# A change to a kernel

A Trainium2 kernel in raw Bass. Each change is traced through the code before it is run; then its result is given, and at the end why.

## The inputs

From the reference program:

~~~python
kernel_name = 'mk_gnn_resnorm_d2_gnn_r32_732ed7'
~~~

The reference program's inputs, by name, type and shape:

~~~text
x: float32 [50000, 128]
src: int32 [25000]
dst: int32 [25000]
edge_attr_128: float32 [25000, 128]
edge_weight1: float32 [25000, 1]
L0_gnn_W1: float32 [2, 128, 128]
L0_gnn_root1: float32 [128, 128]
L0_gnn_b1: float32 [128]
L0_gnn_W2: float32 [2, 128, 128]
L0_gnn_root2: float32 [128, 128]
L0_gnn_b2: float32 [128]
L1_gnn_u: float32 [64, 128]
L1_gnn_W1a: float32 [256, 256]
L1_gnn_b1a: float32 [256]
L1_gnn_W1b: float32 [256, 128]
L1_gnn_b1b: float32 [128]
L1_gnn_W2a: float32 [384, 256]
L1_gnn_b2a: float32 [256]
L1_gnn_W2b: float32 [256, 128]
L1_gnn_b2b: float32 [128]
~~~

## The kernel

This version passes the check below. Parts that the changes do not touch are left out, as marked.

~~~python
from contextlib import ExitStack
import concourse.bass as bass
from concourse import mybir
from concourse.bass import IndirectOffsetOnAxis
ALU = mybir.AluOpType
ACT = mybir.ActivationFunctionType
F32 = mybir.dt.float32
F32R = mybir.dt.float32r
BF16 = mybir.dt.bfloat16
I32 = mybir.dt.int32
AX = mybir.AxisListType
P = 128
D = 128
H = 256
U = 4
# ... lines 16 to 21 stand in the diff
NO_COLUMN = -0.5
WIDTHS = (176, 168, 168)
OFFSETS = (0, 176, 344)
W = len(WIDTHS)
WIDE = max(WIDTHS)
EPS = 1e-5
UNROLL = 8
LEAD = 24
WINDOW_GROUPS = 4
AHEAD = 2
LATE_NODE = 1 << 20
class Group:
    def __init__(self, i, c, count, size, rows, on=True):
        self.i, self.c, self.count, self.size, self.rows, self.on = i, c, count, size, rows, on
        self.static = isinstance(i, int)
    @property
    def number(self):
        return self.i * UNROLL + self.c
    def real(self):
        return self.on and (not self.static or 0 <= self.number < self.count)
    def last(self):
        return self.static and self.number == self.count - 1
    def back(self, n):
        return Group(self.i, self.c - n, self.count, self.size, self.rows, self.on)
    def slot(self, slots):
        return self.c % slots
    def turn(self, slots):
        return self.i * (UNROLL // slots) + self.c // slots
    def follows(self, n):
        return not self.static or self.number >= n
    def done(self, per_group):
        return self.number * per_group + per_group
    def landed(self, per_group, slots):
        return self.turn(slots) * per_group + per_group
# ... lines 56 to 61 left out
def build(nc, x, src, dst, edge_attr, edge_weight, W1, root1, b1, W2, root2, b2,
# ... lines 63 to 72 left out
    SUMMED = E + P
# ... lines 74 to 79 left out
    def run_steps(eng, lag, tail, step, edges=True, nodes=True):
        def at(i, c):
            step(Group(i, c, G, EDGES, E, edges), Group(i, c - lag, G, NODES, N, nodes))
        for c in range(LEAD):
            at(0, c)
        with eng.Fori(LEAD // UNROLL, LOOP_END // UNROLL) as i:
            for c in range(UNROLL):
                at(i, c)
        for c in range(LOOP_END, G + lag + tail):
            at(0, c)
    ctx = ExitStack()
    with ctx:
        def sb(name, shape, dt=F32):
            return ctx.enter_context(nc.sbuf_tensor(name, shape, dt))
        def pb(name, shape, dt=F32):
            return ctx.enter_context(nc.psum_tensor(name, shape, dt))
        def sem(name):
            return nc.alloc_semaphore(name=name)
        def sems(name, n):
            return [sem(f"{name}{k}") for k in range(n)]
# ... lines 100 to 103 left out
        ident = sb("ident", [P, P])
# ... lines 105 to 156 left out
        rel_all = sb("rel_all", [P, BOUNDS])
        w1 = sb("w1", [P, 2, D])
        w2 = sb("w2", [P, 2, D])
        r1 = sb("r1", [P, D])
        r2 = sb("r2", [P, D])
        w1a = sb("w1a", [P, 2, H])
        w1b = sb("w1b", [P, 2, D])
        w2a = sb("w2a", [P, 3, H])
        w2b = sb("w2b", [P, 2, D])
        w1_hi, w1_lo = sb("w1_hi", [P, 2, D], F32R), sb("w1_lo", [P, 2, D], F32R)
        r1_hi, r1_lo = sb("r1_hi", [P, D], F32R), sb("r1_lo", [P, D], F32R)
        w1a_hi, w1a_lo = sb("w1a_hi", [P, 2, H], F32R), sb("w1a_lo", [P, 2, H], F32R)
        w2a_hi, w2a_lo = sb("w2a_hi", [P, 2, H], F32R), sb("w2a_lo", [P, 2, H], F32R)
        b1_col = sb("b1_col", [P, 1])
        b2_col = sb("b2_col", [P, 1])
        one = sb("one", [1, 1])
        b1b_bc = sb("b1b_bc", [P, D])
        b2b_bc = sb("b2b_bc", [P, D])
        b1a_col = sb("b1a_col", [P, 2])
        b2a_col = sb("b2a_col", [P, 2])
        c2_col = sb("c2_col", [P, 2])
# ... lines 178 to 184 stand in the diff
        mess1 = mess_rows[:, :].rearrange("p (k v f) -> p k v f", k=4, v=V)
        mess = mess_rows[:, 0:4 * V * D].rearrange("p (k v f) -> p k v f", k=4, v=V)
        edgeT_hi, edgeT_lo = sb("edgeT_hi", [P, 2, V * EDGES], F32R), sb("edgeT_lo", [P, 2, V * EDGES], F32R)
        edge_hid = sb("edge_hid", [P, 2, 2, EDGES])
        node_in = sb("node_in", [P, 8, U, D])
        window_rows = sb("window_rows", [P, 4 * U * ROW])
        window1 = window_rows[:, :].rearrange("p (k u f) -> p k u f", k=4, u=U)
        window = window_rows[:, 0:4 * U * D].rearrange("p (k u f) -> p k u f", k=4, u=U)
        window_hi, window_lo = sb("window_hi", [P, 2, U, D], F32R), sb("window_lo", [P, 2, U, D], F32R)
        onehot = sb("onehot", [P, 2, W * 2 * P])
        onehot_r = sb("onehot_r", [P, 2, W * WIDE], F32R)
        b1b_mean = sb("b1b_mean", [P, 4, V, D])
        nodeT_hi, nodeT_lo = sb("nodeT_hi", [P, 2, NODES], F32R), sb("nodeT_lo", [P, 2, NODES], F32R)
        aggT_hi, aggT_lo = sb("aggT_hi", [P, 2, NODES], F32R), sb("aggT_lo", [P, 2, NODES], F32R)
        x1T = sb("x1T", [P, 2, NODES])
        node_hid = sb("node_hid", [P, 2, 2, NODES])
        rowsT_hi, rowsT_lo = edgeT_hi[:, :, 0:EDGES], edgeT_hi[:, :, EDGES:2 * EDGES]
        xT = node_hid[:, :, :, :].rearrange("p k m n -> p (k m) n")
        val = sb("val", [P, 4, U, D])
        done = sb("done", [P, 4, U, D])
        stats = sb("stats", [P, 4, U, 6])
# ... lines 206 to 209 left out
        banks = pb("banks", [P, 8, NODES])
        bank = [banks[:, k, :] for k in range(8)]
        def tiles(b):
            return b[:, :].rearrange("p (u f) -> p u f", u=U)
        def at_group(t, g):
            return t[:, bass.ds(g.number, 1), :].rearrange("p a v -> p (a v)")
# ... lines 216 to 223 left out
        class ConvEdges:
            def __init__(self, name, table, w, out_rows, buffer, w_hi=None, w_lo=None):
# ... lines 226 to 229 left out
                self.s_got = sems(name + "_rows_gathered", 4)
                self.s_put = sems(name + "_messages_stored", 4)
                self.s_T = sem(name + "_rows_transposed")
                self.s_xT = sem(name + "_rowsT_copied")
                self.s_mm = sem(name + "_products")
# ... lines 235 to 239 left out
            def transposes(self, pe, g):
                if g.real():
                    if g.follows(1):
                        pe.wait_ge(self.s_xT if self.w_hi is None else self.s_xL, g.back(1).done(1))
                    pe.wait_ge(self.s_got[g.slot(4)], g.landed(16 * V, 4))
                    for v in range(V):
                        mm = pe.transpose(bank[0][:, v * P:(v + 1) * P], erows[:, g.slot(8), v, :], ident[:, :])
                    mm.then_inc(self.s_T, 1)
            def products(self, pe, g):
                if g.real():
                    pe.wait_ge(self.s_xT if self.w_hi is None else self.s_xL, g.done(1))
                    if g.follows(2):
                        pe.wait_ge(self.s_ms, g.back(2).done(1))
                    for v in range(V):
                        both = bank[1 + g.slot(2)][:, v * 2 * D:(v + 1) * 2 * D]
                        if self.w_hi is None:
                            mm = pe.matmul(both, rowsT[:, g.slot(2), v * P:(v + 1) * P],
# ... lines 257 to 261 left out
                    mm.then_inc(self.s_mm, 1)
            def copy_T(self, act, g):
                if g.real():
                    if g.follows(2):
                        act.wait_ge(self.s_mm, g.back(2).done(1))
                    act.wait_ge(self.s_T, g.done(1))
                    act.activation((rowsT if self.w_hi is None else rowsT_hi)[:, g.slot(2), :], bank[0][:, 0:EDGES],
                                   ACT.Copy).then_inc(self.s_xT, 1)
            def low_T(self, dve, g):
                if g.real():
                    if g.follows(2):
                        dve.wait_ge(self.s_mm, g.back(2).done(1))
                    dve.wait_ge(self.s_xT, g.done(1))
                    dve.tensor_tensor(rowsT_lo[:, g.slot(2), :], bank[0][:, 0:EDGES], rowsT_hi[:, g.slot(2), :],
                                      ALU.subtract).then_inc(self.s_xL, 1)
            def first_part(self, act, g, weights):
                if g.real():
                    if g.follows(2):
                        act.wait_ge(self.s_ms, g.back(2).done(1))
                    act.wait_ge(self.s_mm, g.done(1))
                    for v in range(V):
                        a = act.activation(part0[:, g.slot(2), v, :], bank[1 + g.slot(2)][:, v * 2 * D:v * 2 * D + D], ACT.Copy,
                                           scale=at_group(weights, g)[:, v:v + 1])
                    a.then_inc(self.s_t0, 1)
            def mixed(self, dve, g, weights):
                if g.real():
                    if g.follows(4):
                        dve.wait_ge(self.s_put[g.slot(4)], g.back(4).landed(16, 4))
# ... lines 290 to 305 left out
        def gather_rows(pool, g, top, table, s_idx, s_got, s_T):
            if g.real():
                if g.follows(8):
                    pool.wait_ge(s_T, g.back(8).done(1))
                if g.follows(4):
                    pool.wait_ge(s_got[g.slot(4)], g.back(4).landed(16 * V, 4))
                pool.wait_ge(s_idx, g.done(1))
                pool.sem_inc(s_gathers, 1)
                for v in range(V):
                    pool.indirect_dma_start(erows[:, g.slot(8), v, :], None, table,
                                            IndirectOffsetOnAxis(ap=src_now[:, g.slot(8), v:v + 1], axis=0),
                                            bounds_check=top, oob_is_err=False).then_inc(s_got[g.slot(4)], 16)
        def store_messages(sp, g, out_rows, buffer, s_ms, s_put):
            if g.real():
                at = sp.snap(g.base()) if not g.static else g.base()
                sp.wait_ge(s_ms, g.done(1))
                old = (EDGES - NEW_IN_LAST) // V if g.last() else 0
                sp.dma_start(out_rows[bass.ds(at, EDGES), :].rearrange("(p v) f -> p v f", v=V)[old:P, :, :],
                             buffer[old:P, g.slot(4), :, :]).then_inc(s_put[g.slot(4)], 16)
        def finished(eng, *signals):
            for s in signals:
                eng.wait_ge(s, G)
        def edge_group(n):
            return Group(0, n, G, EDGES, E)
# ... lines 330 to 334 left out
        def all_stored(sp, s_put, slots):
            for n in range(G - slots, G):
                g = Group(0, n, G, NODES, N)
                sp.wait_ge(s_put[g.slot(slots)], g.landed(16, slots))
        regs = [ctx.enter_context(nc.sync.register(name=f"window_start{t}")) for t in range(W * WINDOW_GROUPS)]
        def load_windows(sp, n, table, buffer, s_win, s_free, s_put):
            if n.real():
                if s_put is not None and n.c % WINDOW_GROUPS == 0:
                    sp.load(regs, start_row[0:1, bass.ds(n.number * W, W * WINDOW_GROUPS)])
                if n.follows(4):
                    sp.wait_ge(s_free, n.back(4).done(1))
                if s_put is None:
                    for t in range(U):
                        at = n.base() + (SUMMED + t * P)
                        at = sp.snap(at) if not n.static else at
                        sp.dma_start(buffer[:, n.slot(4), t, :], table[bass.ds(at, P), :]).then_inc(s_win[n.slot(4)], 16)
                else:
                    needed = [n.back(-AHEAD)] if not n.static or n.number else [n.back(-k) for k in range(AHEAD + 1)]
                    for g in needed:
                        if g.real():
                            sp.wait_ge(s_put[g.slot(4)], g.landed(16, 4))
                    for t in range(W):
                        at = sp.snap(regs[(n.c % WINDOW_GROUPS) * W + t], min_val=0, max_val=SUMMED - P)
                        sp.dma_start(buffer[:, n.slot(4), t, :], table[bass.ds(at, P), :]).then_inc(s_win[n.slot(4)], 16)
        def windows(joined):
            return (W, OFFSETS, WIDTHS) if joined else (U, [t * P for t in range(U)], [P] * U)
        def four_nodes(table, at):
            return table[bass.ds(at, NODES), :].rearrange("(p u) f -> p u f", u=U)
        def tile_nodes(table, at):
            return table[bass.ds(at, NODES), :].rearrange("(u p) f -> p u f", p=P)
        def load_nodes(sp, n, table, view, s_in, s_used, placed=False):
            if n.real():
                at = n.place() if placed else n.base()
                at = sp.snap(at) if not n.static else at
                if n.follows(4):
                    sp.wait_ge(s_used, n.back(4).done(1))
                sp.dma_start(node_in[:, n.slot(8), :, :], view(table, at)).then_inc(s_in[n.slot(4)], 16)
        def store_nodes(sp, n, table, view, buffer, s_ready, s_put, placed=False):
            if n.real():
                at = n.place() if placed else n.base()
                at = sp.snap(at) if not n.static else at
                sp.wait_ge(s_ready, n.done(1))
                if n.last() and not placed:
                    sp.wait_ge(s_put[n.back(1).slot(4)], n.back(1).landed(16, 4))
                sp.dma_start(view(table, at), buffer[:, n.slot(4), :, :]).then_inc(s_put[n.slot(4)], 16)
        def make_onehot(dve, n, iota, s_ag, out, joined):
            if n.follows(2):
                dve.wait_ge(s_ag, n.back(2).done(1))
            count, width = iota.shape[1], iota.shape[2]
            rel = rel_all[:, bass.ds(n.number * W, W)] if joined else node_col[:, :].to_broadcast([P, U])
# ... lines 385 to 390 left out
        class Norm:
            def __init__(self, name, values, s_v):
# ... lines 393 to 398 left out
                self.s_y = sem(name + "_normed")
# ... lines 400 to 420 left out
            def scales(self, dve, n):
                if n.real():
                    k = n.slot(4)
                    dve.wait_ge(self.s_sd, n.done(1))
                    if n.follows(4):
                        dve.wait_ge(self.s_y, n.back(4).done(1))
# ... lines 427 to 430 left out
            def apply(self, act, n, s_put):
                if n.real():
                    k = n.slot(4)
                    if n.follows(4):
                        act.wait_ge(s_put[k], n.back(4).landed(16, 4))
# ... lines 436 to 438 left out
                    a.then_inc(self.s_y, 1)
# ... lines 440 to 442 left out
        def low_windows(dve, n, buffer, joined):
            count = windows(joined)[0]
            return dve.tensor_tensor(window_lo[:, n.slot(2), 0:count, :], buffer[:, n.slot(4), 0:count, 0:D],
                                     window_hi[:, n.slot(2), 0:count, :], ALU.subtract)
# ... lines 447 to 449 left out
        def sum_messages(table):
# ... lines 451 to 454 left out
            def node_group(number, first):
                with nc.Block() as block:
                    @block.sync
                    def _(sp):
                        sp.dma_start(edges, table[0:P, 0:D]).then_inc(s_in, 16)
                        sp.dma_start(ends[:, 0:2], messages[0][0:P, DEST - 1:ROW]).then_inc(s_in, 16)
                        with sp.Fori(1, EDGE_TILES) as k:
                            at = sp.snap(k * P)
                            sp.wait_ge(s_mm_all, k)
                            sp.dma_start(edges, table[bass.ds(at, P), 0:D]).then_inc(s_in, 16)
                            sp.dma_start(ends[:, 0:2], messages[0][bass.ds(at, P), DEST - 1:ROW]).then_inc(s_in, 16)
# ... lines 466 to 477 left out
                    def _(dve):
                        dve.memset(scratch[:, D:D + 1], 1.0)
                        dve.memset(total, 0.0).then_inc(s_sum, 1)
                        with dve.Fori(0, EDGE_TILES) as k:
                            dve.wait_ge(s_in, k * 32 + 32)
                            dve.tensor_tensor(rel, ends[:, 1:2].to_broadcast([P, U]), tile_starts[:, bass.ds(number * U, U)],
                                              ALU.subtract).then_inc(s_rl, 1)
# ... lines 485 to 509 left out
        def first_phase():
            e = ConvEdges("conv1", x, w1, messages[0], mess1, w1_hi, w1_lo)
            s_x = sems("nodes1_x_loaded", 4)
            s_win = sems("nodes1_windows_loaded", 4)
            s_T = sem("nodes1_x_transposed")
            s_xT = sem("nodes1_xT_and_high_copied")
            s_wh = sem("nodes1_window_nodes_and_high_ready")
            s_lo = sem("nodes1_xT_low_windows_low_onehot_ready")
            s_ag = sem("nodes1_root_and_means")
# ... lines 519 to 523 left out
            s_px1 = sems("nodes1_x1_stored", 4)
            s_pz = sems("nodes1_z_stored", 4)
            x1, z = val, done
            LAG = 8
            def sync(sp, edges, nodes):
                joined = edges and nodes
                def step(g, n):
                    e.store(sp, g.back(3))
                    load_nodes(sp, n.back(-3), x, four_nodes, s_x, s_T)
                    load_windows(sp, n.back(-2), messages[0], window1, s_win, s_ag, e.s_put if joined else None)
# ... lines 534 to 539 left out
            def gpsimd(pool, edges, nodes):
                top = pool.to_reg(N - 1)
                def step(g, n):
# ... lines 543 to 546 left out
                    if n.real():
                        if n.follows(2):
                            pool.wait_ge(s_ag, n.back(2).done(1))
                        pool.wait_ge(s_win[n.slot(4)], n.landed(16 * windows(edges and nodes)[0], 4))
                        pool.tensor_tensor(rel_all[:, bass.ds(n.number * W, W)], window1[:, n.slot(4), 0:W, DEST],
                                           starts[:, bass.ds(n.number * W, W)], ALU.subtract)
                        high_windows(pool, n, window1, edges and nodes).then_inc(s_wh, 1)
                run_steps(pool, LAG, 0, step, edges, nodes)
            def tensor(pe, edges, nodes):
                def step(g, n):
                    if n.real():
                        if n.follows(1):
                            pe.wait_ge(s_xT, n.back(1).done(1))
                        pe.wait_ge(s_x[n.slot(4)], n.landed(16, 4))
                        for u in range(U):
                            mm = pe.transpose(tiles(bank[3])[:, u, :], node_in[:, n.slot(8), u, :], ident[:, :])
# ... lines 563 to 567 left out
                    if n1.real():
# ... lines 569 to 577 left out
                        for t in range(count):
                            at, nq = offsets[t] // U, widths[t] // U
                            for part in (window_hi, window_lo):
                                mm = pe.matmul(columns[:, :, at:at + nq], part[:, n1.slot(2), t, :], hot[:, t, :, 0:nq],
                                               start=False, stop=(t == count - 1 and part is window_lo))
                        mm.then_inc(s_ag, 1)
                    e.products(pe, g.back(1))
                    n2 = n.back(2)
                    if n2.real():
# ... lines 587 to 589 left out
                        for u in range(U):
                            mm = pe.transpose(tiles(bank[6])[:, u, :], x1T[:, n2.slot(2), u * P:(u + 1) * P], ident[:, :])
# ... lines 592 to 596 left out
            def scalar(act, edges, nodes):
                joined = edges and nodes
                def step(g, n):
# ... lines 600 to 603 left out
                    if n3.real():
                        if n3.follows(4):
                            act.wait_ge(s_px1[n3.slot(4)], n3.back(4).landed(16, 4))
                        act.wait_ge(s_T1, n3.done(1))
                        act.activation(x1[:, n3.slot(4), :, :], tiles(bank[6]), ACT.Copy).then_inc(s_x1, 1)
                    if n.real():
                        if n.follows(2):
                            act.wait_ge(s_ag, n.back(2).done(1))
# ... lines 612 to 614 left out
                        act.activation(nodeT_hi[:, n.slot(2), :], bank[3][:, :], ACT.Copy)
                        act.activation(xT[:, n.slot(4), :], bank[3][:, :], ACT.Copy).then_inc(s_xT, 1)
                    e.copy_T(act, g)
                    n1 = n.back(1)
                    if n1.real():
                        if n1.follows(2):
                            act.wait_ge(s_r2, n1.back(2).done(1))
                        act.wait_ge(s_ag, n1.done(1))
# ... lines 623 to 627 left out
            def vector(dve, edges, nodes):
# ... lines 629 to 631 left out
                def step(g, n):
# ... lines 633 to 638 left out
                    if n3.real():
                        if n3.follows(4):
                            dve.wait_ge(s_pz[n3.slot(4)], n3.back(4).landed(16, 4))
                        dve.wait_ge(s_r2, n3.done(1))
                        dve.scalar_tensor_tensor(out=in_order(z[:, n3.slot(4), :, :]), in0=tiles(bank[7]), scalar=b2_col[:, :],
# ... lines 644 to 647 left out
                    if n.real():
                        iota, count = (node_iota_u, W) if joined else (tile_iota_u, U)
                        dve.wait_ge(s_wh, n.done(1))
                        make_onehot(dve, n, every_window(iota[:, :, :].rearrange("p u q -> p (u q)"), count), s_ag, onehot_r, joined)
                        low_windows(dve, n, window1, joined)
                        dve.wait_ge(s_xT, n.done(1))
                        dve.tensor_tensor(nodeT_lo[:, n.slot(2), :], xT[:, n.slot(4), :], nodeT_hi[:, n.slot(2), :], ALU.subtract).then_inc(s_lo, 1)
                run_steps(dve, LAG, 3, step, edges, nodes)
            signals = Signals()
            signals.e, signals.s_ag, signals.s_x1T, signals.s_x1, signals.s_z, signals.s_px1, signals.s_pz = e, s_ag, s_x1T, s_x1, s_z, s_px1, s_pz
            return Programs(sync, gpsimd, tensor, scalar, vector), signals
        def second_phase(first):
            e = ConvEdges("conv2", x1_tab, w2, messages[1], mess)
            s_x = sems("nodes2_z_loaded", 4)
            s_win = sems("nodes2_windows_loaded", 4)
            s_oh = sem("nodes2_onehot_ready")
            s_ag = sem("nodes2_means")
            s_put = sems("nodes2_y_stored", 4)
            norm = Norm("nodes2", [tiles(bank[4 + k]) for k in range(4)], s_ag)
            LAG = 10
            def sync(sp, edges, nodes):
                joined = edges and nodes
                def step(g, n):
                    load_windows(sp, n.back(-3), messages[1], window, s_win, s_ag, e.s_put if joined else None)
# ... lines 672 to 675 left out
            def gpsimd(pool, edges, nodes):
                top = pool.to_reg(N - 1)
                if edges and nodes:
                    finished(pool, first.e.s_T)
                    all_stored(pool, first.s_px1, 4)
                if edges:
                    fetch_sources(pool, edge_group(0), e.s_idx, e.s_T)
                    e.gather(pool, edge_group(0), top)
                    e.gather(pool, edge_group(1), top)
                run_steps(pool, LAG, 0, lambda g, n: e.gather(pool, g.back(-2), top), edges, nodes)
            def tensor(pe, edges, nodes):
                joined = edges and nodes
                if joined:
                    finished(pe, first.e.s_xL, first.e.s_ms, first.s_x1T, first.s_x1, first.s_z)
                def step(g, n):
                    e.transposes(pe, g)
                    if n.real():
                        pe.wait_ge(s_win[n.slot(4)], n.landed(16 * windows(joined)[0], 4))
                        pe.wait_ge(s_oh, n.done(1))
                        if n.follows(4):
                            pe.wait_ge(norm.s_y, n.back(4).done(1))
                        sums = bank[4 + n.slot(4)]
                        pe.wait_ge(s_x[n.slot(4)], n.landed(16, 4))
                        for u in range(U):
                            pe.matmul(tiles(sums)[:, u, :], node_in[:, n.slot(8), u, :], ident[:, :],
                                      start=(u == 0), stop=False, is_transpose=True)
                        pairs = [(t, u, 2 * t + u - t) for t in range(W) for u in (t, t + 1)] if joined else [(t, t, t) for t in range(U)]
                        for t, u, k in pairs:
                            mm = pe.matmul(tiles(sums)[:, u, :], onehot[:, n.slot(2), k * P:(k + 1) * P], window[:, n.slot(4), t, :],
                                           start=False, stop=((t, u, k) == pairs[-1]))
                        mm.then_inc(s_ag, 1)
                    e.products(pe, g.back(1))
                run_steps(pe, LAG, 0, step, edges, nodes)
            def scalar(act, edges, nodes):
                joined = edges and nodes
                if joined:
                    finished(act, first.e.s_mm, first.e.s_ms, first.s_z)
                    all_stored(act, first.s_pz, 4)
                def step(g, n):
# ... lines 715 to 718 left out
                    load_nodes(act, n.back(-3), z_tab, four_nodes, s_x, s_ag, placed=True)
                    store_nodes(act, n.back(4), y_tab, four_nodes, done, norm.s_y, s_put, placed=True)
                run_steps(act, LAG, 4, step, edges, nodes)
                if nodes:
                    all_stored(act, s_put, 4)
            def vector(dve, edges, nodes):
                joined = edges and nodes
                if joined:
                    finished(dve, first.s_ag)
                def step(g, n):
                    if n.real():
                        make_onehot(dve, n, two_tiles_iota[:, :, :] if joined else every_window(node_iota[:, :], U), s_ag, onehot,
                                    joined).then_inc(s_oh, 1)
                    n1 = n.back(1)
                    if n1.real():
                        norm.moments(dve, n1)
                    e.mixed(dve, g.back(2), u_mean if joined else u_all)
                    norm.scales(dve, n.back(2))
                run_steps(dve, LAG, 2, step, edges, nodes)
            signals = Signals()
            signals.e, signals.s_ag, signals.s_y, signals.s_put = e, s_ag, norm.s_y, s_put
            return Programs(sync, gpsimd, tensor, scalar, vector), signals
# ... lines 741 to 751 stand in the diff
            s_ms = sem("mlp1_messages_ready")
            s_x = sems("nodes3_y_loaded", 4)
            s_win = sems("nodes3_windows_loaded", 4)
            s_put = sems("nodes3_out_stored", 4)
            s_T = sem("nodes3_y_transposed")
            s_hi = sem("nodes3_yT_high_ready")
            s_lo = sem("nodes3_yT_low_ready")
            s_xb = sem("nodes3_y_plus_bias")
            s_wh = sem("nodes3_windows_high_ready")
            s_wl = sem("nodes3_windows_low_and_onehot_ready")
            s_bm = sem("mlp1_bias_means_ready")
            s_ag = sem("nodes3_means")
            s_ah = sem("nodes3_meansT_high_ready")
            s_al = sem("nodes3_meansT_low_ready")
            s_h = sem("nodes3_hidden_products")
            s_hr = sem("nodes3_hidden_ready")
            s_o = sem("nodes3_output_products")
            norm = Norm("nodes3", [val[:, k, :, :] for k in range(4)], sem("nodes3_value_ready"))
            LAG = 9
            def sync(sp, edges, nodes):
                joined = edges and nodes
# ... lines 773 to 782 stand in the diff
                    if joined and n.static and n.number == -3:
                        finished(sp, second.s_ag)
                        all_stored(sp, second.s_put, 4)
                    load_nodes(sp, n.back(-3), y_tab, four_nodes, s_x, s_T, placed=True)
                    load_windows(sp, n.back(-2), messages[2], window, s_win, s_ag, s_eput if joined else None)
                    store_nodes(sp, n.back(5), out, tile_nodes, done, norm.s_y, s_put)
                if edges:
                    load_attr(edge_group(0))
                run_steps(sp, LAG, 5, step, edges, nodes)
                if edges:
                    all_stored(sp, s_eput, 4)
                if nodes:
                    all_stored(sp, s_put, 4)
            def gpsimd(pool, edges, nodes):
                top = pool.to_reg(NODE_GROUPS * NODES - 1)
                def gather(g):
                    fetch_sources(pool, g.back(-1), s_idx, s_eT, src_y)
                    gather_rows(pool, g, top, y_tab, s_idx, s_got, s_eT)
                def step(g, n):
                    gather(g.back(-2))
                    if n.real():
# ... lines 804 to 814 stand in the diff
                        pool.wait_ge(s_T, n.done(1))
                        pool.tensor_tensor(node_in[:, n.slot(8), :, :], node_in[:, n.slot(8), :, :],
                                           b2b_bc[:, :].unsqueeze(1).to_broadcast([P, U, D]), ALU.add).then_inc(s_xb, 1)
                        if not edges:
                            high_windows(pool, n, window, False).then_inc(s_wh, 1)
                if edges and nodes:
                    finished(pool, second.e.s_T)
                    all_stored(pool, second.s_put, 4)
                if edges:
                    pool.wait_ge(s_y_rows, 1)
                    fetch_sources(pool, edge_group(0), s_idx, s_eT, src_y)
                    gather(edge_group(0))
                    gather(edge_group(1))
                run_steps(pool, LAG, 0, step, edges, nodes)
            def tensor(pe, edges, nodes):
                joined = edges and nodes
                if joined:
                    finished(pe, second.e.s_xT, second.e.s_ms, second.s_y)
                def step(g, n):
# ... lines 834 to 845 stand in the diff
                            pe.wait_ge(s_lo, n.back(1).done(1))
                        pe.wait_ge(s_x[n.slot(4)], n.landed(16, 4))
                        for u in range(U):
                            mm = pe.transpose(tiles(bank[3])[:, u, :], node_in[:, n.slot(8), u, :], ident[:, :])
# ... lines 850 to 855 stand in the diff
                        k = g1.slot(2)
                        for m in range(2):
                            mm = split_product(pe, bank[1][:, m * EDGES:(m + 1) * EDGES], [
                                (w1a_hi[:, 1, m * P:(m + 1) * P], w1a_lo[:, 1, m * P:(m + 1) * P], edgeT_hi[:, k, 0:EDGES], edgeT_lo[:, k, 0:EDGES]),
                                (w1a_hi[:, 0, m * P:(m + 1) * P], w1a_lo[:, 0, m * P:(m + 1) * P], edgeT_hi[:, k, EDGES:2 * EDGES], edgeT_lo[:, k, EDGES:2 * EDGES]),
                            ])
                        mm.then_inc(s_eH, 1)
                    if n.real():
                        pe.wait_ge(s_wl, n.done(1))
                        if n.follows(1):
                            pe.wait_ge(s_al, n.back(1).done(1))
                        count, offsets, widths = windows(joined)
                        hot = onehot_r[:, n.slot(2), 0:count * widths[0]].rearrange("p (t q) -> p t q", t=count)
                        for t in range(count):
                            at, width = offsets[t], widths[t]
                            for part in (window_hi, window_lo):
                                mm = pe.matmul(bank[4][:, at:at + width], part[:, n.slot(2), t, :], hot[:, t, 0:width],
                                               start=(part is window_hi), stop=(part is window_lo))
                        mm.then_inc(s_ag, 1)
                    g2 = g.back(2)
                    if g2.real():
                        pe.wait_ge(s_er, g2.done(1))
# ... lines 878 to 888 left out
                            if n1.follows(1):
                                pe.wait_ge(s_hr, n1.number * 2 - 1 + m)
                            split_product(pe, bank[5 + m][:, :], [
                                (w2a_hi[:, 0, m * P:(m + 1) * P], w2a_lo[:, 0, m * P:(m + 1) * P], nodeT_hi[:, k, :], nodeT_lo[:, k, :]),
                                (w2a_hi[:, 1, m * P:(m + 1) * P], w2a_lo[:, 1, m * P:(m + 1) * P], aggT_hi[:, k, :], aggT_lo[:, k, :]),
                            ]).then_inc(s_h, 1)
                    n2 = n.back(2)
                    if n2.real():
                        pe.wait_ge(s_hr, n2.done(2))
                        if n2.follows(1):
                            pe.wait_ge(norm.s_v, n2.back(1).done(1))
                        for u in range(U):
                            pe.matmul(tiles(bank[7])[:, u, :], node_hid[:, n2.slot(2), 0, u * P:(u + 1) * P], w2b[:, 0, :], start=True, stop=False)
                            mm = pe.matmul(tiles(bank[7])[:, u, :], node_hid[:, n2.slot(2), 1, u * P:(u + 1) * P], w2b[:, 1, :], start=False, stop=True)
                        mm.then_inc(s_o, 1)
                run_steps(pe, LAG, 2, step, edges, nodes)
            def scalar(act, edges, nodes):
                joined = edges and nodes
                if joined:
                    all_stored(act, second.s_put, 4)
                def step(g, n):
                    if g.real():
# ... lines 911 to 917 stand in the diff
                        act.wait_ge(s_T, n.done(1))
                        act.activation(nodeT_hi[:, n.slot(2), :], bank[3][:, :], ACT.Copy).then_inc(s_hi, 1)
                    norm.deviation(act, n.back(3))
                    g1 = g.back(1)
                    if g1.real():
                        if g1.follows(2):
                            act.wait_ge(s_eo, g1.back(2).done(1))
                        act.wait_ge(s_eH, g1.done(1))
                        for m in range(2):
                            a = act.activation(edge_hid[:, g1.slot(2), m, :], bank[1][:, m * EDGES:(m + 1) * EDGES], ACT.Relu, bias=b1a_col[:, m:m + 1])
                        a.then_inc(s_er, 1)
                    if n.real():
                        act.wait_ge(s_ag, n.done(1))
                        act.activation(aggT_hi[:, n.slot(2), :], bank[4][:, :], ACT.Copy).then_inc(s_ah, 1)
                    norm.apply(act, n.back(4), s_put)
                    n1 = n.back(1)
                    if n1.real():
                        if n1.follows(2):
                            act.wait_ge(s_o, n1.back(2).done(1))
                        for m in range(2):
                            act.wait_ge(s_h, n1.number * 2 + (m + 1))
                            act.activation(node_hid[:, n1.slot(2), m, :], bank[5 + m][:, :], ACT.Relu, bias=c2_col[:, m:m + 1]).then_inc(s_hr, 1)
                run_steps(act, LAG, 4, step, edges, nodes)
# ... lines 941 to 949 stand in the diff
                                    joined)
                        dve.wait_ge(s_wh, n.done(1))
                        low_windows(dve, n, window, joined).then_inc(s_wl, 1)
                    if g.real():
# ... lines 954 to 960 stand in the diff
                        dve.wait_ge(s_hi, n.done(1))
                        dve.tensor_tensor(nodeT_lo[:, n.slot(2), :], bank[3][:, :], nodeT_hi[:, n.slot(2), :], ALU.subtract).then_inc(s_lo, 1)
                    n3 = n.back(3)
                    if n3.real():
                        if n3.follows(4):
                            dve.wait_ge(norm.s_y, n3.back(4).done(1))
                        dve.wait_ge(s_xb, n3.done(1))
                        dve.wait_ge(s_o, n3.done(1))
                        dve.tensor_tensor(val[:, n3.slot(4), :, :], tiles(bank[7]), node_in[:, n3.slot(8), :, :], ALU.add).then_inc(norm.s_v, 1)
                    norm.moments(dve, n3)
                    if n.real():
                        dve.wait_ge(s_ah, n.done(1))
                        dve.tensor_tensor(aggT_lo[:, n.slot(2), :], bank[4][:, :], aggT_hi[:, n.slot(2), :], ALU.subtract).then_inc(s_al, 1)
                    g2 = g.back(2)
                    if g2.real():
                        if g2.follows(4):
                            dve.wait_ge(s_eput[g2.slot(4)], g2.back(4).landed(16, 4))
                        dve.wait_ge(s_eo, g2.done(1))
                        if joined:
                            dve.wait_ge(s_bm, g2.done(1))
                            for v in range(V):
# ... lines 982 to 992 left out
        second, second_signals = second_phase(first_signals)
# ... lines 994 to 1014 left out
        with nc.Block() as block:
            @block.sync
            def _(sp):
                sp.wait_ge(s_fill, 2)
                full = dst[EDGES - HALO:EDGES - HALO + 1]
                rows_of = bass.AP(full.tensor, full.offset, [[EDGES, FULL - 1], [1, SPAN]])
# ... lines 1021 to 1032 left out
            def _(act):
# ... lines 1034 to 1049 left out
                act.activation(u_all[:, :, :].rearrange("p g v -> p v g"), by_tile[:, 1, :, :], ACT.Copy)
                act.activation(omu_all[:, :, :].rearrange("p g v -> p v g"), by_tile[:, 1, :, :], ACT.Copy,
                               scale=-1.0, bias=1.0).then_inc(s_ll, 1)
                act.wait_ge(s_w, 16 * WEIGHTS)
                act.activation(w1_hi[:, :, :], w1[:, :, :], ACT.Copy)
                act.activation(r1_hi[:, :], r1[:, :], ACT.Copy)
                act.activation(w1a_hi[:, :, :], w1a[:, :, :], ACT.Copy)
                act.activation(w2a_hi[:, :, :], w2a[:, 0:2, :], ACT.Copy).then_inc(s_whi, 1)
            @block.gpsimd
            def _(pool):
                pool.memset(dst_i[:, 0:HALO], -1).then_inc(s_fill, 1)
                pool.memset(dst_i[:, SPAN - HALO:SPAN], LATE_NODE).then_inc(s_fill, 1)
                pool.memset(ident[:, :], 0.0).then_inc(s_c0, 1)
# ... lines 1063 to 1070 left out
                pool.affine_select(out=ident[:, :], in_=ident[:, :], compare_op=ALU.not_equal, fill=1.0,
# ... lines 1072 to 1081 left out
                for t in range(W):
                    at = OFFSETS[t] - t * P
                    pool.iota(two_tiles_iota[:, t, at:at + WIDTHS[t]], [[1, WIDTHS[t]]], base=0, channel_multiplier=0,
# ... lines 1085 to 1090 left out
                fetch_sources(pool, edge_group(0), first_signals.e.s_idx, first_signals.e.s_T)
                for n in range(EARLY - 1):
                    first_signals.e.gather(pool, edge_group(n), top)
                gather_rows(pool, edge_group(EARLY - 1), top, x, first_signals.e.s_idx, first_signals.e.s_got,
                            first_signals.e.s_T)
            @block.tensor
            def _(pe):
# ... lines 1098 to 1107 left out
                for v in range(V):
                    pe.transpose(bank[2][:, v * G:(v + 1) * G], src_f[:, v:EDGES:V], ident[0:G, 0:G])
                pe.wait_ge(s_u, 32)
                for v in range(V):
                    mm = pe.transpose(bank[2][:, (V + v) * G:(V + v + 1) * G], u_n[:, v:EDGES:V], ident[0:G, 0:G])
                mm.then_inc(s_pr, 1)
                pe.wait_ge(s_op, FIRST_ROWS_COUNTED)
                for k in range(W):
                    mm = pe.matmul(bank[7][0:1, k * BP:(k + 1) * BP], first_col[:, k:k + 1], ident[0:BP, 0:BP], start=True, stop=True)
# ... lines 1117 to 1124 left out
            def _(dve):
# ... lines 1126 to 1144 left out
                dve.scalar_tensor_tensor(out=chosen[:, :], in0=starts[0:G, :], scalar=heads[:, 0:1], in1=beyond[:, :],
                                         op0=ALU.is_gt, op1=ALU.subtract).then_inc(s_op, 1)
# ... lines 1147 to 1171 left out
                dve.tensor_tensor(over[:, :], first_row[:, W - 1:NT:W], limit[:, :], ALU.subtract).then_inc(s_st, 1)
                dve.tensor_tensor(tile_edges[:, 0:NT - 1], first_row[:, 1:NT], first_row[:, 0:NT - 1], ALU.subtract).then_inc(s_st, 1)
                dve.tensor_scalar(tile_edges[:, NT - 1:NT], first_row[:, NT - 1:NT], -1.0, float(E), ALU.mult, ALU.add).then_inc(s_st, 1)
                dve.wait_ge(s_st, 13)
                dve.tensor_tensor(tile_edges[:, NT - W - 1:NT - W], first_row[:, NT:NT + 1], first_row[:, NT - W - 1:NT - W],
                                  ALU.subtract).then_inc(s_st, 1)
# ... lines 1178 to 1192 left out
        def edge_inverses(dve):
# ... lines 1194 to 1200 left out
            dve.tensor_tensor(w1_lo[:, :, :], w1[:, :, :], w1_hi[:, :, :], ALU.subtract)
# ... lines 1202 to 1212 left out
        def transpose_ends(pe):
            pe.wait_ge(s_op, INVERSE_READY)
            for v in range(V):
                pe.transpose(bank[3][:, v * G:(v + 1) * G], edge_inv[:, v:EDGES:V], ident[0:G, 0:G])
                mm = pe.transpose(bank[3][:, (V + v) * G:(V + v + 1) * G], dst_f[:, HALO + v:HALO + EDGES:V], ident[0:G, 0:G])
# ... lines 1218 to 1231 left out
        def weights_low(dve):
            dve.tensor_tensor(r1_lo[:, :], r1[:, :], r1_hi[:, :], ALU.subtract)
            dve.tensor_tensor(w1a_lo[:, :, :], w1a[:, :, :], w1a_hi[:, :, :], ALU.subtract)
            dve.tensor_tensor(w2a_lo[:, :, :], w2a[:, 0:2, :], w2a_hi[:, :, :], ALU.subtract)
# ... lines 1236 to 1255 left out
        with nc.If(flag > 0):
            for programs, table in ((first, messages[0]), (second, messages[1]), (third, messages[2])):
# ... lines 1258 to 1260 left out
        with nc.Else():
            with nc.Block() as block:
                @block.sync
                def _(sp):
                    first.sync(sp, True, True)
                    second.sync(sp, True, True)
                    third.sync(sp, True, True)
                @block.gpsimd
                def _(pool):
                    first.gpsimd(pool, True, True)
                    second.gpsimd(pool, True, True)
                    third.gpsimd(pool, True, True)
                @block.tensor
                def _(pe):
                    first.tensor(pe, True, True)
                    second.tensor(pe, True, True)
                    third.tensor(pe, True, True)
                @block.scalar
                def _(act):
                    first.scalar(act, True, True)
                    second.scalar(act, True, True)
                    third.scalar(act, True, True)
                @block.vector
                def _(dve):
                    first.vector(dve, True, True)
                    second.vector(dve, True, True)
# ... lines 1287 to 1306 left out
~~~

## The check

Each version is built for the chip and then run in the instruction-level simulator with its race detector on. The run must end, and the outputs must be finite and agree with the reference within bounds. A version can fail by a data race, a semaphore race, a deadlock, NaN or inf, wrong values, a read of memory that it has not written, or a refusal by the build. The simulator fills memory that was never written with NaN and refuses most reads of bytes that still belong to an earlier tile.

## Change 1, to the kernel above

~~~diff
--- before.py
+++ after.py
@@ -16,6 +16,7 @@
 NODES = U * P
 V = 2
 EDGES = V * P
+Q = 32
 DEST = D
 ROW = D + 1
 NO_NODE = -1.0
@@ -178,7 +179,7 @@
         u_col = sb("u_col", [P, 1])
         src_now = sb("src_now", [P, 8, V], I32)
         erows = sb("erows", [P, 8, V, D])
-        attr = sb("attr", [P, 4, V, D])
+        attr_blocks = sb("attr_blocks", [P, 2, EDGES])
         rowsT = sb("rowsT", [P, 2, EDGES])
         part0 = sb("part0", [P, 2, V, D])
         mess_rows = sb("mess_rows", [P, 4 * V * ROW])
@@ -741,11 +742,14 @@
         def third_phase(first, second):
             s_idx = sem("mlp1_sources_ready")
             s_got = sems("mlp1_rows_gathered", 4)
-            s_at = sems("mlp1_attributes_loaded", 4)
+            s_at = sems("mlp1_attributes_loaded", 2)
             s_eput = sems("mlp1_messages_stored", 4)
+            s_aT = sem("mlp1_attributes_transposed")
             s_eT = sem("mlp1_rows_transposed")
-            s_eh = sem("mlp1_edgeT_high_ready")
-            s_el = sem("mlp1_edgeT_low_ready")
+            s_ath = sem("mlp1_attributesT_high_ready")
+            s_atl = sem("mlp1_attributesT_low_ready")
+            s_eh = sem("mlp1_rowsT_high_ready")
+            s_el = sem("mlp1_rowsT_low_ready")
             s_eH = sem("mlp1_hidden_products")
             s_er = sem("mlp1_hidden_ready")
             s_eo = sem("mlp1_output_products")
@@ -773,10 +777,12 @@
                 def load_attr(g):
                     if g.real():
                         at = sp.snap(g.base()) if not g.static else g.base()
-                        if g.follows(4):
-                            sp.wait_ge(s_eT, g.back(4).done(1))
-                        sp.dma_start(attr[:, g.slot(4), :, :],
-                                     edge_attr[bass.ds(at, EDGES), :].rearrange("(p v) f -> p v f", v=V)).then_inc(s_at[g.slot(4)], 16)
+                        if g.follows(2):
+                            sp.wait_ge(s_aT, g.back(2).done(1))
+                        for a in range(P // Q):
+                            sp.dma_start(attr_blocks[a * Q:(a + 1) * Q, g.slot(2), :].rearrange("j (v b i) -> j v b i", v=V, i=Q),
+                                         edge_attr[bass.ds(at, EDGES), a * Q:(a + 1) * Q].rearrange("(b j v) i -> j v b i", v=V, j=Q)
+                                         ).then_inc(s_at[g.slot(2)], 16)
                 def step(g, n):
                     load_attr(g.back(-1))
                     store_messages(sp, g.back(4), messages[2], mess, s_ms, s_eput)
@@ -804,11 +810,18 @@
                         if n.follows(2):
                             pool.wait_ge(s_ag, n.back(2).done(1))
                         pool.wait_ge(s_win[n.slot(4)], n.landed(16 * windows(edges and nodes)[0], 4))
-                    if edges and nodes and g.real():
+                    if g.real():
                         if g.follows(4):
                             pool.wait_ge(s_ms, g.back(4).done(1))
+                        if g.follows(2):
+                            pool.wait_ge(s_eH, g.back(2).done(1))
+                        pool.wait_ge(s_aT, g.done(1))
                         pool.tensor_tensor(b1b_mean[:, g.slot(4), :, :], b1b_bc[:, :].unsqueeze(1).to_broadcast([P, V, D]),
                                            at_group(inv_all, g).unsqueeze(2).to_broadcast([P, V, D]), ALU.mult).then_inc(s_bm, 1)
+                        pool.tensor_copy(edgeT_hi[:, g.slot(2), 0:EDGES], rowsT[:, g.slot(2), :]).then_inc(s_ath, 1)
+                        pool.wait_ge(s_ath, g.done(1))
+                        pool.tensor_tensor(edgeT_lo[:, g.slot(2), 0:EDGES], rowsT[:, g.slot(2), :], edgeT_hi[:, g.slot(2), 0:EDGES],
+                                           ALU.subtract).then_inc(s_atl, 1)
                     if n.real():
                         if edges:
                             high_windows(pool, n, window, True).then_inc(s_wh, 1)
@@ -834,12 +847,9 @@
                     if g.real():
                         if g.follows(1):
                             pe.wait_ge(s_el, g.back(1).done(1))
-                        pe.wait_ge(s_at[g.slot(4)], g.landed(16, 4))
-                        for v in range(V):
-                            pe.transpose(tiles(bank[0])[:, v, :], attr[:, g.slot(4), v, :], ident[:, :])
                         pe.wait_ge(s_got[g.slot(4)], g.landed(16 * V, 4))
                         for v in range(V):
-                            mm = pe.transpose(tiles(bank[0])[:, V + v, :], erows[:, g.slot(8), v, :], ident[:, :])
+                            mm = pe.transpose(tiles(bank[0])[:, v, :], erows[:, g.slot(8), v, :], ident[:, :])
                         mm.then_inc(s_eT, 1)
                     if n.real():
                         if n.follows(1):
@@ -850,6 +860,7 @@
                         mm.then_inc(s_T, 1)
                     g1 = g.back(1)
                     if g1.real():
+                        pe.wait_ge(s_atl, g1.done(1))
                         pe.wait_ge(s_el, g1.done(1))
                         if g1.follows(1):
                             pe.wait_ge(s_er, g1.back(1).done(1))
@@ -911,7 +922,7 @@
                         if g.follows(2):
                             act.wait_ge(s_eH, g.back(2).done(1))
                         act.wait_ge(s_eT, g.done(1))
-                        act.activation(edgeT_hi[:, g.slot(2), :], bank[0][:, :], ACT.Copy).then_inc(s_eh, 1)
+                        act.activation(edgeT_hi[:, g.slot(2), EDGES:2 * EDGES], bank[0][:, 0:EDGES], ACT.Copy).then_inc(s_eh, 1)
                     if n.real():
                         if n.follows(2):
                             act.wait_ge(s_h, n.back(2).done(2))
@@ -941,9 +952,17 @@
             def vector(dve, edges, nodes):
                 joined = edges and nodes
                 if joined:
-                    finished(dve, second.s_ag, second.s_y)
+                    finished(dve, second.e.s_mm, second.s_ag, second.s_y)
                     all_stored(dve, second.e.s_put, 4)
                     all_stored(dve, first.s_px1, 4)
+                def transpose_attr(dve, g):
+                    if g.real():
+                        if g.follows(2):
+                            dve.wait_ge(s_atl, g.back(2).done(1))
+                        dve.wait_ge(s_at[g.slot(2)], g.landed(16 * (P // Q), 2))
+                        dve.transpose(rowsT[:, g.slot(2), :], attr_blocks[:, g.slot(2), :]).then_inc(s_aT, 1)
+                if edges:
+                    transpose_attr(dve, edge_group(0))
                 def step(g, n):
                     if n.real():
                         make_onehot(dve, n, every_window(wide_iota[:, :], W) if joined else every_window(node_iota[:, :], U), s_ag, onehot_r,
@@ -954,7 +973,9 @@
                         if g.follows(2):
                             dve.wait_ge(s_eH, g.back(2).done(1))
                         dve.wait_ge(s_eh, g.done(1))
-                        dve.tensor_tensor(edgeT_lo[:, g.slot(2), :], bank[0][:, :], edgeT_hi[:, g.slot(2), :], ALU.subtract).then_inc(s_el, 1)
+                        dve.tensor_tensor(edgeT_lo[:, g.slot(2), EDGES:2 * EDGES], bank[0][:, 0:EDGES],
+                                          edgeT_hi[:, g.slot(2), EDGES:2 * EDGES], ALU.subtract).then_inc(s_el, 1)
+                        transpose_attr(dve, g.back(-1))
                     if n.real():
                         if n.follows(2):
                             dve.wait_ge(s_h, n.back(2).done(2))
~~~

### Trace

1. Hunks in order.
- Q = 32 is added.
- `attr` [P,4,V,D] becomes `attr_blocks` [P,2,EDGES].
- Semaphores: `s_at` goes from 4 to 2; `s_aT`, `s_ath`, `s_atl` are new.
- SP: four DMAs per group fill `attr_blocks`, waiting on `s_aT`.
- Pool: the block runs for every real g, and copies `rowsT` to `edgeT_hi` and `edgeT_lo` columns 0:256.
- PE: attribute transposes leave bank 0; rows move to tiles 0 and 1.
- PE: hidden product also waits `s_atl`.
- ACT: writes only columns 256:512 of `edgeT_hi`.
- DVE: start waits add `second.e.s_mm`; `transpose_attr` is new; the low part covers columns 256:512.

2. Layout. EDGES = 256, and "(b j v) i" with v=2, j=32 gives b=4, so edge = 64b + 2j + v. The destination partition is 32a + j and the column is 128v + 32b + i, holding feature 32a + i. The Trainium skill's VectorE page says a DVE transpose handles each 32×32 block independently. Swapping j and i gives partition 32a + i and column 128v + 32b + j. The old PE form put edge 2p + v at column 128v + p, and p = 32b + j gives the same edge. Four values of a cover all 128 features. The values and order agree.

3. DMA legality. The SBUF side has j as dim 0 with one partition per step, and v, b, i stay inside the row, in bounds (2·4·32 = 256). The source has strides 2D, D, 64D, 1, with runs of 128 bytes, 256 runs per DMA. The destination starts at partitions 0, 32, 64, 96. This is legal, and far under the descriptor limit.

4. Semaphore `s_at`. Each group adds 4·16 = 64 to slot g%2. Group 0 waits 64 on slot 0; group 2 has turn 1 and waits 128. In the loop, c+1 = 8 gives slot 0 and turn i·4+4, which is right. Can group 2's increments help meet group 0's wait? SP waits `s_aT >= g.back(2).done(1)` = 1 before issuing group 2, and `s_aT` reaches 1 only after DVE passed its wait of 64. The same wait closes the overwrite of `attr_blocks` slot 0.

5. `rowsT` entry. Phase 2 has `w_hi` None, so ACT writes `rowsT` and PE reads it for products. DVE writes slot 0 before its steps. Is the last PE read over? `finished(dve, second.e.s_mm, ...)` waits G, and `mm.then_inc(self.s_mm, 1)` sits on the last matmul; PE matmuls complete in order. ACT's writes come before those products through `s_xT`. Ordered.

6. `rowsT` reuse. At DVE step 1, `transpose_attr` handles group 2 and waits `s_atl >= 1`. The Pool subtract of group 0 raises it; the earlier Pool copy is complete because `pool.wait_ge(s_ath, g.done(1))` precedes the subtract. A middle trip g=40 transposes 41 and waits 40, meaning group 39 is finished. The last: g=G-1 asks for group G, not real. Every group 0..G-1 gets one transpose.

7. Pool read-after-write. Consecutive Pool instructions are no barrier, and the subtract reads `edgeT_hi` just written by the copy. The `s_ath` wait orders it. Pool reads `rowsT` only after `s_aT >= g+1`.

8. `edgeT_hi` and `edgeT_lo` columns 0:256. Pool waits `s_eH` of g-2, so the PE read of the same slot has ended. PE waits both `s_atl` and `s_el` of g1 before the product. ACT and DVE write the disjoint upper half under their own `s_eH` waits. Phase 1 used `rowsT_hi = edgeT_hi[:, :, 0:EDGES]`: Pool's entry waits `second.e.s_T` at G, which PE raises after all its phase 1 products, and those had waited on the ACT copy and DVE subtract (`s_xL`). The old contents are therefore dead.

9. Bank 0. `tiles(bank[0])[:, v, :]` for v=0,1 covers columns 0:256; ACT and DVE read 0:EDGES. PE waits `s_el` of g-1, which follows `s_eh`, so both readers are done. The lost PE wait on `s_at` served only the attribute operand, now read by DVE. Weight pairing stays: `w1a[:,1]` with columns 0:256 (attributes), `w1a[:,0]` with 256:512 (rows).

10. Deadlock, first trips. DVE transposes 0 in its prologue after SP's load, so `s_aT` = 1. Pool step 0 passes and gives `s_atl` = 1. DVE step 0 needs `s_eh` 1, from ACT, from PE step 0, from the Pool prologue gather; it then transposes group 1. Pool step 1 needs `s_aT` 2. No loop here.

11. Deadlock, middle step g. Pool needs `s_eH` of g-2 (PE step g-1), `s_aT` of g (DVE step g-1) and `s_ms` of g-4 (DVE step g-2). PE step g-1 reaches that product needing `s_atl` of g-2 and `s_got` of g-1, issued at Pool step g-3. DVE step g-1 needs `s_wh` of step g-1, which Pool raises at the end of its step g-1, and `s_eh` of g-1. SP's load of g is in SP step g-1 and waits for the transpose of g-2. SP's window loads in step g-2 wait on stored group (g-2)-5. Every edge goes to an earlier step, or within step g-1 in the order Pool, DVE. Could Pool step g-1's `s_wh` wait on DVE step g-1? Its block needs `s_aT` of g-1, made at DVE step g-2. No cycle.

12. Edges-only path. Pool now also computes `b1b_mean` from `inv_all`, though DVE waits `s_bm` only when joined. Whether `inv_all` is written on that branch is in left-out lines. With nodes only, edge groups are not real. The joined path reads `inv_all` as before.

13. Operands. Pool reads and writes SBUF only. DVE transposes fp32 SBUF with both sizes multiples of 32. The F32R outputs keep high plus low splitting; for a Pool copy's rounding to F32R the Trainium skill does not say, so a small doubt stays. Space shrinks: 4096 to 2048 bytes per partition. Semaphores rise by one net.

14. Weighing. No fault is found. The riskiest new access is DVE overwriting `rowsT` slot (g+1)%2 while Pool may read it; `dve.wait_ge(s_atl, g.back(2).done(1))` closes it, and at entry `second.e.s_mm` does. The change is expected to pass, with remaining doubt over the unseen `inv_all` branch and builder details.

Verdict before the run: it passes the check (chance of passing: 84 in 100).

### Result

The version passed the check. It also gave the right result on a Trainium2 chip.

## Why change 1 passed

A near version failed with a data race:

~~~text
PsumBankConflict: PSUM bank conflict (core 0): PE WRITE(banks) and the earlier DVE WRITE(banks) both use PSUM bank 0, partitions 0-31, and nothing orders them: the earlier instruction is DVE instruction #2116 and engine PE is only synchronized with DVE instructions through #2115.
Prior Instruction I-30032 : DVE StreamTranspose wait:S[mlp1_attributes_loaded0]>=64 out=[dt.float32@banks_set:[[4096, 128], [1, 256]]] in=[dt.float32@attr_blocks_set:[[1024, 128], [1, 256]]]  update:S[mlp1_attributes_transposed]++1
[cut]
~~~

From that version to this one (the hunks that bear on the fault; 3 others are left out):

~~~diff
--- before.py
+++ after.py
@@ -809,9 +811,16 @@
                             pool.wait_ge(s_ag, n.back(2).done(1))
                         pool.wait_ge(s_win[n.slot(4)], n.landed(16 * windows(edges and nodes)[0], 4))
-                    if edges and nodes and g.real():
+                    if g.real():
                         if g.follows(4):
                             pool.wait_ge(s_ms, g.back(4).done(1))
+                        if g.follows(2):
+                            pool.wait_ge(s_eH, g.back(2).done(1))
+                        pool.wait_ge(s_aT, g.done(1))
                         pool.tensor_tensor(b1b_mean[:, g.slot(4), :, :], b1b_bc[:, :].unsqueeze(1).to_broadcast([P, V, D]),
                                            at_group(inv_all, g).unsqueeze(2).to_broadcast([P, V, D]), ALU.mult).then_inc(s_bm, 1)
+                        pool.tensor_copy(edgeT_hi[:, g.slot(2), 0:EDGES], rowsT[:, g.slot(2), :]).then_inc(s_ath, 1)
+                        pool.wait_ge(s_ath, g.done(1))
+                        pool.tensor_tensor(edgeT_lo[:, g.slot(2), 0:EDGES], rowsT[:, g.slot(2), :], edgeT_hi[:, g.slot(2), 0:EDGES],
+                                           ALU.subtract).then_inc(s_atl, 1)
                     if n.real():
                         if edges:
@@ -841,5 +850,5 @@
                         pe.wait_ge(s_got[g.slot(4)], g.landed(16 * V, 4))
                         for v in range(V):
-                            mm = pe.transpose(tiles(bank[0])[:, V + v, :], erows[:, g.slot(8), v, :], ident[:, :])
+                            mm = pe.transpose(tiles(bank[0])[:, v, :], erows[:, g.slot(8), v, :], ident[:, :])
                         mm.then_inc(s_eT, 1)
                     if n.real():
@@ -852,4 +861,5 @@
                     g1 = g.back(1)
                     if g1.real():
+                        pe.wait_ge(s_atl, g1.done(1))
                         pe.wait_ge(s_el, g1.done(1))
                         if g1.follows(1):
@@ -912,7 +922,6 @@
                         if g.follows(2):
                             act.wait_ge(s_eH, g.back(2).done(1))
-                        act.wait_ge(s_aT, g.done(1))
                         act.wait_ge(s_eT, g.done(1))
-                        act.activation(edgeT_hi[:, g.slot(2), :], bank[0][:, :], ACT.Copy).then_inc(s_eh, 1)
+                        act.activation(edgeT_hi[:, g.slot(2), EDGES:2 * EDGES], bank[0][:, 0:EDGES], ACT.Copy).then_inc(s_eh, 1)
                     if n.real():
                         if n.follows(2):
@@ -944,13 +953,13 @@
                 joined = edges and nodes
                 if joined:
-                    finished(dve, second.e.s_xT, second.s_ag, second.s_y)
+                    finished(dve, second.e.s_mm, second.s_ag, second.s_y)
                     all_stored(dve, second.e.s_put, 4)
                     all_stored(dve, first.s_px1, 4)
                 def transpose_attr(dve, g):
                     if g.real():
-                        if g.follows(1):
-                            dve.wait_ge(s_el, g.back(1).done(1))
-                        dve.wait_ge(s_at[g.slot(4)], g.landed(16 * (P // Q), 4))
-                        dve.transpose(bank[0][:, 0:EDGES], attr_blocks[:, g.slot(4), :]).then_inc(s_aT, 1)
+                        if g.follows(2):
+                            dve.wait_ge(s_atl, g.back(2).done(1))
+                        dve.wait_ge(s_at[g.slot(2)], g.landed(16 * (P // Q), 2))
+                        dve.transpose(rowsT[:, g.slot(2), :], attr_blocks[:, g.slot(2), :]).then_inc(s_aT, 1)
                 if edges:
                     transpose_attr(dve, edge_group(0))
@@ -965,5 +974,6 @@
                             dve.wait_ge(s_eH, g.back(2).done(1))
                         dve.wait_ge(s_eh, g.done(1))
-                        dve.tensor_tensor(edgeT_lo[:, g.slot(2), :], bank[0][:, :], edgeT_hi[:, g.slot(2), :], ALU.subtract).then_inc(s_el, 1)
+                        dve.tensor_tensor(edgeT_lo[:, g.slot(2), EDGES:2 * EDGES], bank[0][:, 0:EDGES],
+                                          edgeT_hi[:, g.slot(2), EDGES:2 * EDGES], ALU.subtract).then_inc(s_el, 1)
                         transpose_attr(dve, g.back(-1))
                     if n.real():
~~~

The easiest place to break is where the DVE transpose lands and who else uses that memory. Here it writes SBUF, `dve.transpose(rowsT[:, g.slot(2), :], ...)`, so in this phase bank 0 is written only by PE. `pe.wait_ge(s_el, g.back(1).done(1))` holds those writes behind the DVE read, which itself followed ACT's.

The near version transposed into `bank[0][:, 0:EDGES]`. PE meanwhile wrote `tiles(bank[0])[:, V + v, :]`: other columns of the same bank, with no wait on `s_aT`. In the printed hunks only ACT waited for it. The message names DVE #2116 with `mlp1_attributes_loaded0>=64`, which is group 0 (4·16). PE was synchronized only through #2115. The PE side is likely the group 0 row transpose. The rule, from the Trainium skill's PSUM page and the message alike, is that two engines must be ordered per bank and quadrant, not per column.

Leaving PSUM makes `rowsT` the new shared buffer. At entry `second.e.s_mm` closes the old PE reads. For reuse, DVE waits `s_atl` of group g-2, raised by Pool's last reader. Pool waits `s_aT` before reading, and `s_eH` of g-2 before overwriting `edgeT_hi`. PE waits `s_atl` before the product.

The trace in hindsight. Steps 5, 6, 8 and 9 decided it; the forecast's reasons hold. Step 11 is false at "Every edge goes to an earlier step, or within step g-1 in the order Pool, DVE": DVE step g-1 also needs `s_eh` from ACT of the same step, which needs `s_eT` from PE of that step, and PE then needs `s_wl` from DVE. These same-step edges still form no cycle, since PE raises `s_eT` before it waits `s_wl`. Step 11 is also inexact where it says that Pool raises `s_wh` at the end of its step: with edges, `high_windows` raises it before Pool waits `s_T` and adds the bias, which does not change the conclusion. The result settles the Pool copy into F32R for the tested inputs, in the simulator and on the chip. Step 12 left the `inv_all` branch to unseen lines.

To carry over. When a transpose moves from PE to DVE, check which engines write its destination's PSUM bank, even at other columns. If it goes to a reused SBUF buffer instead, check the last reader both at phase entry and per slot.
